# A change to a kernel

A Trainium2 kernel in raw Bass. Each change is traced through the code before it is run; then its result is given, and at the end why.

## The inputs

The reference program's inputs, by name, type and shape:

~~~text
x: float32 [12500, 16]
src: int32 [412500]
dst: int32 [412500]
edge_attr_8: float32 [412500, 8]
edge_weight1: float32 [412500, 1]
L0_gnn_edge_w: float32 [3, 8, 256]
L0_gnn_edge_b: float32 [3, 256]
L0_gnn_root_w: float32 [3, 16, 16]
L0_gnn_root_b: float32 [3, 16]
L0_gnn_bn_gamma: float32 [2, 16]
L0_gnn_bn_beta: float32 [2, 16]
L0_gnn_pred_w: float32 [16, 16]
L0_gnn_pred_b: float32 [16]
L1_gnn_W: float32 [16, 16]
L1_gnn_b: float32 [16]
~~~

## The kernel

This version passes the check below. Parts that the changes do not touch are left out, as marked.

~~~python
import numpy as np
import concourse.bass as bass
from concourse import mybir
from contextlib import ExitStack
F32, BF16, F16, I32 = mybir.dt.float32, mybir.dt.bfloat16, mybir.dt.float16, mybir.dt.int32
F32R = mybir.dt.float32r
ALU = mybir.AluOpType
ACT = mybir.ActivationFunctionType
AX = mybir.AxisListType
P = 128
N, D, EF, E, LAYERS = 12500, 16, 8, 412500, 3
FB = EF + 1
ROW = FB * D
NB = -(-N // P)
NPAD = NB * P
LAST = N - (NB - 1) * P
T = 26
CHUNKS = 124
STREAM = T * CHUNKS
EPAD = P * STREAM
SLOTS = 2
GB = 7
# ... lines 23 to 33 stand in the diff
HEAD = 4
W0, W1, W2 = 104, 64, 62
PE_EDGES = TP_KEYS * P
FAR = 2.0 ** 90
# ... lines 38 to 44 stand in the diff
        self.sem, self.n = sem, 0
def build(nc, io):
    ctx = ExitStack()
    def sb(name, shape, dt=F32):
        return ctx.enter_context(nc.sbuf_tensor(name, shape, dt))
    def sem(name):
        return Count(ctx.enter_context(nc.semaphore(name)))
    def slots(make, name, *a):
        return [make(f"{name}{s}", *a) for s in range(SLOTS)]
    with ctx:
        conv_table = nc.dram_tensor("conv_table", (NPAD, ROW), F32, kind="Internal").ap()
        max_table = nc.dram_tensor("max_table", (NPAD, D), F32, kind="Internal").ap()
        scanned = nc.dram_tensor("scanned", (EPAD, D), F32, kind="Internal").ap()
        key_rows = nc.dram_tensor("key_rows", (CHUNKS, 2, PE_EDGES), F16, kind="Internal").ap()
# ... lines 59 to 63 left out
        same_first = sb("same_first", [P, CHUNKS])
# ... lines 65 to 69 left out
        ident = sb("ident", [P, P])
        ones = sb("ones", [P, P])
        lanes = sb("lanes", [P, P])
        real = sb("real", [P, 1])
        conv_w = sb("conv_w", [GB * D + 1, GB * CW])
        lin_w = sb("lin_w", [GB * D + 1, 2, GB * D])
        gamma = sb("gamma", [P, LAYERS - 1, D])
        beta = sb("beta", [P, LAYERS - 1, D])
        ends_i = sb("ends_i", [P, NB], I32)
        rank = sb("rank", [P, 3, NB])
# ... lines 80 to 86 stand in the diff
        sink = sb("sink", [P, 1])
        edge_i = sb("edge_i", [P, 4], I32)
        edge_m = sb("edge_m", [P, 6])
        head_lo = sb("head_lo", [P, P])
        head_hi = sb("head_hi", [P, NB])
        head_lo_i = sb("head_lo_i", [P, 2], I32)
        row_i = sb("row_i", [D, 3, P], I32)
# ... lines 94 to 99 left out
        idx = slots(sb, "idx", [P, T], I32)
        G = slots(sb, "gathered", [P, T, ROW])
        attr_pair = sb("attr_pair", [P, SLOTS * T * EF])
        attr = [attr_pair[:, s * T * EF:(s + 1) * T * EF].rearrange("p (t f) -> p t f", f=EF) for s in range(SLOTS)]
        attr1 = [attr_pair[:, s * T:(s + 1) * T] for s in range(SLOTS)]
        pe_attr = slots(sb, "pe_attr", [P, TP_CONV, FB])
        msg = sb("msg", [P, D, T])
        flags = slots(sb, "flags", [P, D, T], BF16)
        run_pair = sb("run_pair", [P, SLOTS, T, D])
        run = [run_pair[:, s, :, :] for s in range(SLOTS)]
        parts = [sb(f"part{k}", [P, ZONES * NEAR, D], F32R) for k in range(2)]
        zone_lane = sb("zone_lane", [P, ZONES + 1])
        near_mask = sb("near_mask", [P, NEAR, D], BF16)
        key_pair = sb("key_pair", [P, SLOTS, 2, PE_EDGES], F16)
        keys, nears = ([key_pair[:, s, k, :] for s in range(SLOTS)] for k in range(2))
        apart = slots(sb, "apart", [P, PE_EDGES], F16)
# ... lines 116 to 122 stand in the diff
        hs = slots(sb, "hs", [P, GB * D + 1])
        hT = slots(sb, "hT", [GB * D + 1, P])
        rows = slots(sb, "rows", [P, GB, ROW])
        scan = [r[:, :, :].rearrange("p b c -> p (b c)")[:, 0:D * T].rearrange("p (d t) -> p d t", t=T) for r in rows]
        pT = [ctx.enter_context(nc.psum_tensor(f"pT{s}", [P, 512], F32)) for s in range(SLOTS)]
        pY = [ctx.enter_context(nc.psum_tensor(f"pY{s}", [P, 3, 512], F32)) for s in range(SLOTS)]
        pE = pY[0]
        pA = pT[1]
        pG = [b[:, 0:NEAR * D] for b in (pY[0][:, 2, :], pY[1][:, 0, :], pY[1][:, 1, :], pY[1][:, 2, :])]
# ... lines 132 to 148 left out
        s_rowsfree = slots(sem, "s_rowsfree")
        s_keys = sem("s_keys")
        s_hotk = slots(sem, "s_hotk")
        s_gath = sem("s_gath")
        s_pick = sem("s_pick")
        s_xt = sem("s_xt")
        s_xeT = sem("s_xeT")
# ... lines 156 to 162 stand in the diff
        s_a = sem("s_a")
        s_tab = sem("s_tab")
        s_out = sem("s_out")
        tick = {e: sem(f"s_tick_{e}") for e in ("pool", "act", "dve", "pe", "sp")}
        programs = {e: [] for e in ("sync", "gpsimd", "scalar", "vector", "tensor")}
        def on(engine):
            return programs[engine].append
        def gate(eng, who, s, value):
            eng.wait_ge(s.sem, value)
            if who in ("pool", "act", "sp"):
                eng.sem_inc(tick[who].sem, 1)
        def bump(s, n=1):
            s.n += n
            return s.n
        first_loads = [(node_id, io["node_id"]), (row_first, io["row_first"]), (dst, io["dst"]), (x, io["x"]),
                       (ident, io["ident"]), (conv_w, io["conv_w"][0])]
        loads = [(pe_src, io["pe_src"]), (src, io["src"]), (lanes, io["lanes"]),
                 (real, io["real"]), (lin_w, io["lin_w"]), (gamma, io["gamma"]), (beta, io["beta"]),
                 (edge_i, io["borders"]), (zone_lane, io["zone_lane"]), (near_mask, io["near_mask"]),
                 (row_i, io["borders_row"]), (edge_w, io["edge_w"][0])]
        def sync_start(e):
            for lot, s in ((first_loads, s_first), (loads, s_in)):
                for tile, ap in lot:
                    e.dma_start(tile[tuple(slice(None) for _ in tile.shape)], ap).then_inc(s.sem, 16)
        on("sync")(sync_start)
        bump(s_in, 16 * len(loads))
        IN_ALL = s_in.n
        FIRST_ALL = bump(s_first, 16 * len(first_loads))
        def step(e, ins):
            ins.then_inc(s_step.sem, 1)
            s_step.n += 1
            e.wait_ge(s_step.sem, s_step.n)
        def tt(e, out, a, b, op):
            return e.tensor_tensor(out, a, b, op)
        INIT_ALL = 3 + 3 * SLOTS
        zone_f = nears[0][0:CHUNKS, :]
        def vector_start(e):
            e.memset(ones[:, :], 1.0).then_inc(s_init.sem, 1)
            for s in range(SLOTS):
                e.memset(hs[s][:, :], 1.0).then_inc(s_init.sem, 1)
                e.memset(scan[s][:, :, :], 0.0).then_inc(s_init.sem, 1)
                e.memset(pe_attr[s][:, :, :], 1.0).then_inc(s_init.sem, 1)
                e.sem_inc(s_free[s].sem, 1)
                e.memset(parts[s][:, NB:ZONES * NEAR, :].bitcast(F32), 0.0)
# ... lines 207 to 209 left out
        def vector_same(e):
            step(e, e.memset(same[:, 0:1], 0.0))
            step(e, e.tensor_tensor(same[:, 1:STREAM], dst[:, 1:STREAM], dst[:, 0:STREAM - 1], ALU.is_equal))
            firsts = same[:, :].rearrange("p (c t) -> p c t", t=T)[:, :, 0]
            step(e, e.tensor_copy(same_first[:, :], firsts))
            e.memset(firsts, 0.0).then_inc(s_init.sem, 1)
        def vector_masks(e):
            e.wait_ge(s_in.sem, IN_ALL)
            first, last, prev_last, next_first = (edge_i[:, k:k + 1] for k in range(4))
            tt(e, edge_m[:, 0:1], first, prev_last, ALU.is_equal)
            tt(e, edge_m[:, 1:2], first, last, ALU.is_equal)
            step(e, tt(e, edge_m[:, 2:3], next_first, last, ALU.is_equal))
            step(e, tt(e, edge_m[:, 3:4], edge_m[:, 1:2], edge_m[:, 2:3], ALU.mult))
            step(e, e.tensor_scalar(edge_m[:, 4:5], edge_m[:, 3:4], -1.0, 1.0, ALU.mult, ALU.add))
            e.tensor_scalar(head_lo_i[:, 0:1], first, P - 1, None, ALU.bitwise_and)
            step(e, e.tensor_scalar(head_lo_i[:, 1:2], first, 7, None, ALU.logical_shift_right))
            step(e, e.tensor_copy(edge_m[:, 0:2], head_lo_i[:, 0:2]))
            step(e, e.tensor_scalar(head_lo[:, :], lanes[:, :], edge_m[:, 0:1], edge_m[:, 4:5],
                                    ALU.is_equal, ALU.mult))
            step(e, e.tensor_scalar(head_hi[:, :], lanes[:, 0:NB], edge_m[:, 1:2], None, ALU.is_equal))
            rf, rpl, rpf = (row_i[:, k, :] for k in range(3))
            tt(e, row_m[:, 0, :], rf, rpl, ALU.is_equal)
            step(e, tt(e, row_m[:, 1, :], rpf, rpl, ALU.is_equal))
            step(e, tt(e, row_m[:, 2, :], row_m[:, 0, :], row_m[:, 1, :], ALU.mult))
            e.tensor_scalar(row_m[:, 3, :], row_m[:, 0, :], BIG, -BIG, ALU.mult, ALU.add)
            step(e, e.tensor_scalar(row_m[:, 4, :], row_m[:, 2, :], BIG, -BIG, ALU.mult, ALU.add))
            step(e, e.tensor_scalar(zone_f, pe_src, float(NEAR * P), None, ALU.is_ge))
            for z in range(2, ZONES):
                step(e, e.scalar_tensor_tensor(zone_f, pe_src, float(z * NEAR * P), zone_f, ALU.is_ge, ALU.add))
            step(e, e.scalar_tensor_tensor(pe_tmp, zone_f, -float(NEAR * P), pe_src, ALU.mult, ALU.add))
            step(e, e.tensor_scalar(pe_tmp, pe_tmp, 7, None, ALU.logical_shift_right))
            step(e, e.tensor_copy(keys[1][0:CHUNKS, :], pe_tmp))
            step(e, e.tensor_scalar(pe_src, pe_src, P - 1, None, ALU.bitwise_and))
            e.scalar_tensor_tensor(keys[0][0:CHUNKS, :], zone_f, float(P), pe_src, ALU.mult,
# ... lines 244 to 246 left out
        def masks_and_keys():
            on("vector")(vector_masks)
            v = bump(s_v)
            def sync_keys(e):
                e.wait_ge(s_v.sem, v)
                for k, half in enumerate(keys):
                    e.dma_start(key_rows[:, k, :], half[0:CHUNKS, :]).then_inc(s_keys.sem, 16)
                e.wait_ge(s_keys.sem, 32)
            on("sync")(sync_keys)
        def credits(name, engine, counts):
            def f(e):
                for c in counts:
                    e.sem_inc(c.sem, 1)
            on(engine)(f)
            for c in counts:
                c.n = 1
        for c in s_free:
            c.n = 1
        credits("sp", "sync", [s_runfree] + s_rowsfree)
# ... lines 266 to 273 stand in the diff
        s_abs.n = 2
        credits("dve", "vector", s_rows)
        for c in s_rows:
            c.n = 1
        def spread(t):
            return t.unsqueeze(2).to_broadcast([P, NB, D])
        def norm_relu():
            a0 = s_a.n
            bump(s_a)
            bump(s_v)
            v0 = s_v.n
            def vec(e):
                step(e, e.tensor_reduce(stat[:, :], x[:, :, :], AX.X, ALU.add))
                step(e, e.tensor_scalar(stat[:, :], stat[:, :], 1.0 / D, None, ALU.mult))
                step(e, tt(e, h[:, :, :], x[:, :, :], spread(stat[:, :]), ALU.subtract))
                step(e, tt(e, tmp[:, :, :], h[:, :, :], h[:, :, :], ALU.mult))
                step(e, e.tensor_reduce(stat2[:, :], tmp[:, :, :], AX.X, ALU.add))
                e.tensor_scalar(stat2[:, :], stat2[:, :], 1.0 / D, LN_EPS, ALU.mult,
# ... lines 292 to 294 left out
                step(e, tt(e, tmp[:, :, :], h[:, :, :], spread(stat2[:, :]), ALU.mult))
# ... lines 296 to 302 left out
        def publish_h():
            bump(s_v)
            on("vector")(lambda e: e.memset(sink[:, :], 0.0).then_inc(s_v.sem, 1))
        def node_product(weights, width, out_fn, store, wait_weights=None):
# ... lines 307 to 309 left out
            per_bank = 512 // width if width * GB > 512 else GB
# ... lines 311 to 313 left out
            def act_stage(e, i, s):
                hf = h[:, :, :].rearrange("p b d -> p (b d)")
                e.copy(hs[s][:, 0:GB * D], hf[:, bass.ds((i * SLOTS + s) * GB * D, GB * D)]
                       ).then_inc(s_hs[s].sem, 1)
            def act_pair(e, i, more):
                for s in range(SLOTS):
# ... lines 320 to 323 left out
                    e.copy(hT[s][:, :], pT[s][0:GB * D + 1, 0:P]).then_inc(s_hT[s].sem, 1)
# ... lines 325 to 333 left out
            def pe_turn(e, i, s):
                gate(e, "pe", s_hs[s], i + (b["hs"][s] + 1))
                e.transpose(pT[s][0:GB * D + 1, 0:P], hs[s][:, :], ident[:, :]).then_inc(s_tr[s].sem, 1)
            def pe_pair(e, i, more):
                for s in range(SLOTS):
                    gate(e, "pe", s_hT[s], i + (b["hT"][s] + 1))
                    if more:
                        pe_turn(e, i + 1, s)
                    gate(e, "pe", s_rows[s], i + b["rows"][s])
                    for n, (k, m) in enumerate(pieces):
                        ins = e.matmul(pY[s][:, n, 0:m * width], hT[s][:, :],
                                       weights[:, k * width:(k + m) * width], start=True, stop=True)
                    ins.then_inc(s_mm[s].sem, 1)
            def pe(e):
                if wait_weights is not None:
                    e.wait_ge(wait_weights[0].sem, wait_weights[1])
                for s in range(SLOTS):
                    pe_turn(e, 0, s)
# ... lines 352 to 355 left out
            def vec(e):
                with e.Fori(0, GROUPS // SLOTS) as i:
                    for s in range(SLOTS):
# ... lines 359 to 361 left out
                        for n, (k, m) in enumerate(pieces):
                            ps = pY[s][:, n, 0:m * width].rearrange("p (b c) -> p b c", c=width)
                            ins = out_fn(e, s, ps, i * SLOTS + s, k, m)
                        ins.then_inc(s_rows[s].sem, 1)
            on("vector")(vec)
            if store:
                def sp(e):
                    with e.Fori(0, it) as i:
# ... lines 370 to 373 left out
                        for s in range(SLOTS):
                            gate(e, "sp", store_sems[s], i * 16 + 16)
                            e.sem_inc(s_rowsfree[s].sem, 1)
                    e.sem_inc(s_tab.sem, 1)
                on("sync")(sp)
                bump(s_tab)
            for cs in (s_hs, s_tr, s_hT, s_mm, s_rows) + ((s_rowsfree,) if store else ()):
                for c in cs:
                    bump(c, it)
        def pool_gather(name, table, width, steps, iters, ready):
            got = slots(sem, f"s_got_{name}")
            b_idx = [c.n for c in s_idx]
            def pool(e):
                for c, v in ready:
                    e.wait_ge(c.sem, v)
                with e.Fori(0, iters) as i:
                    for s in range(SLOTS):
                        gate(e, "pool", s_idx[s], i + (b_idx[s] + 1))
                        for t in range(steps):
                            e.indirect_dma_start(
                                out=G[s][:, t, 0:width], out_offset=None, in_=table[:, :],
                                in_offset=bass.IndirectOffsetOnAxis(ap=idx[s][:, t:t + 1], axis=0)
                            ).then_inc(got[s].sem, 16)
            on("gpsimd")(pool)
            for c in s_free + s_idx:
                bump(c, iters)
            return got
        def node_gather(name, indices, indices_ready, table, width, ready, vec_group):
            b_free = [c.n for c in s_free]
            iters = GROUPS // SLOTS
            def act(e):
                e.wait_ge(s_v.sem, indices_ready)
                with e.Fori(0, iters) as i:
                    for s in range(SLOTS):
                        gate(e, "act", s_free[s], i + b_free[s])
                        e.copy(idx[s][:, 0:GB], indices[:, bass.ds((i * SLOTS + s) * GB, GB)]
                               ).then_inc(s_idx[s].sem, 1)
            on("scalar")(act)
            got = pool_gather(name, table, width, GB, iters, ready)
            def vec(e):
                with e.Fori(0, iters) as i:
                    for s in range(SLOTS):
                        gate(e, "dve", got[s], (i + 1) * (16 * GB))
                        vec_group(e, i, s)
            on("vector")(vec)
        def load_keys(e, keyed, n):
            e.dma_start(key_pair[:, :, :, :].rearrange("p s k e -> p (s k e)"),
                        key_pairs[bass.ds(n, 1), :].to_broadcast([P, SLOTS * 2 * PE_EDGES])
                        ).then_inc(keyed.sem, 16)
        def hot_zones(e, n, s, zones, b_abs):
            at = n * (2 * ZONES) + (b_abs + zones[0] * 2)
            for k, z in enumerate(zones):
                gate(e, "act", s_abs, at + (k - 1))
                e.activation(apart[k][:, :], keys[s][:, :], ACT.Abs, bias=zone_lane[:, z:z + 1]
                             ).then_inc(s_abs.sem, 1)
            for k, z in enumerate(zones):
                gate(e, "act", s_abs, at + (k + 1))
                e.activation(hot_key[s][:, z, :], apart[k][:, :], ACT.Relu, bias=1.0, scale=-1.0
# ... lines 432 to 435 left out
        def hots_end(e, i, s, b_abs):
            hot_zones(e, i * SLOTS + s, s, (2, 3), b_abs)
            e.activation(not_near[s][:, :], nears[s][:, :], ACT.Abs,
                         bias=zone_lane[:, ZONES:ZONES + 1], scale=FAR).then_inc(s_hotk[s].sem, 1)
# ... lines 440 to 459 left out
        def edges(name, table, width, attr_dram, attr_width, ready, is_max, v_parts, keyed):
            tp = TP_MAX if is_max else TP_CONV
            tg = T - tp
            iters = CHUNKS // SLOTS
            first, last = (0, 0), (iters - 1, 1)
            b_free, b_run, b_hotk = ([c.n for c in cs] for cs in (s_free, s_run, s_hotk))
            b_rf = s_runfree.n
# ... lines 467 to 473 stand in the diff
                i, s = c
                return (i, 1) if s == 0 else (i + 1, 0)
            def number(c):
                return c[0] * SLOTS + c[1]
            pair = SLOTS * T * attr_width
            def load_attr(e, i):
                e.dma_start(attr_pair[:, 0:pair], attr_dram[:, bass.ds(i * pair, pair)]).then_inc(loaded.sem, 16)
            def sp_body(e, i, more_keys, more_attr):
                if more_attr:
                    gate(e, "sp", s_factors, i * SLOTS + (b_fac + SLOTS))
# ... lines 484 to 490 left out
                e.dma_start(scanned_rows[:, bass.ds(i * (SLOTS * T * D), SLOTS * T * D)],
                            run_pair[:, :, :, :].rearrange("p s t d -> p (s t d)")).then_inc(stored.sem, 16)
                gate(e, "sp", stored, i * 16 + 16)
                e.sem_inc(s_runfree.sem, 1)
            def sp(e):
# ... lines 496 to 498 left out
                with e.Fori(0, iters - 2) as i:
                    sp_body(e, i, True, True)
                sp_body(e, iters - 2, False, True)
                sp_body(e, iters - 1, False, False)
                e.sem_inc(s_tab.sem, 1)
            on("sync")(sp)
            bump(s_tab)
            def since_bank(j):
# ... lines 507 to 558 stand in the diff
                for s in range(SLOTS):
                    e.wait_ge(s_rows[s].sem, rows_taken[s])
                pe_hots(e, first)
                for j in range(HEAD):
                    pe_step(e, first, j)
                pe_body(e, first, (0, 1))
                with e.Fori(0, iters - 1) as i:
                    pe_body(e, (i, 1), (i + 1, 0))
# ... lines 567 to 590 stand in the diff
                e.copy(flags[s][:, :, :], same[:, bass.ds(number(c) * T, T)].unsqueeze(1).to_broadcast([P, D, T])
                       ).then_inc(s_flags[s].sem, 1)
            def act_store(e, c):
                i, s = c
                gate(e, "act", s_scan[s], i + (b_scan[s] + 1))
                gate(e, "act", s_runfree, i + b_rf)
                e.copy(run[s][:, :, :], scan[s][:, :, :].rearrange("p d t -> p t d")).then_inc(s_run[s].sem, 1)
# ... lines 598 to 607 stand in the diff
                    hots_end(e, *c3, b_abs)
            def act(e):
                e.wait_ge(s_init.sem, INIT_ALL + is_max)
                act_body(e, None, (0, 0), (1, 0))
                act_body(e, (0, 0), (0, 1), (1, 1))
                with e.Fori(1, iters - 1) as i:
                    act_body(e, (i - 1, 1), (i, 0), (i + 1, 0))
                    act_body(e, (i, 0), (i, 1), (i + 1, 1))
                act_body(e, (iters - 2, 1), (iters - 1, 0), None)
                act_body(e, (iters - 1, 0), last, None)
                act_store(e, last)
            on("scalar")(act)
            def pick(e, c, j):
                i, s = c
                gate(e, "dve", s_gath, number(c) * tp + (b_gath + j + 1))
                e.tensor_reduce(xe[s][:, j * D:(j + 1) * D], pG[j % BANKS].rearrange("p (r d) -> p d r", d=D),
# ... lines 624 to 640 stand in the diff
                n = number(c)
                marks = [0]
                g = G[s]
                def mark(ins):
                    ins.then_inc(s_step.sem, 1)
                    marks[0] += 1
                    return marks[0]
                def need(k):
                    gate(e, "dve", s_step, n * MARKS + (base[0] + k))
                def next_picks(*js):
                    for j in js:
                        if c1 is not None and j < tp:
                            pick(e, c1, j)
                def head_picks(*js):
                    for j in js:
                        if c2 is not None:
                            pick(e, c2, j)
                def pool_columns_read():
                    if c2 is not None:
                        indices(e, (i + 1, s))
                def first_row():
                    by, join = (ALU.add, ALU.max) if is_max else (ALU.mult, ALU.add)
                    return mark(e.scalar_tensor_tensor(msg[:, :, 0], scan[1 - s][:, :, T - 1],
# ... lines 664 to 668 left out
                gate(e, "dve", s_factors, n + (b_fac + 1))
                gate(e, "dve", got[s], i * (16 * tg) + 16 * tg)
                if is_max:
                    by = pA[:, 0:T].unsqueeze(2).to_broadcast([P, T, D])
                    m_g = mark(tt(e, rows_of(0, tg), g[:, 0:tg, 0:D], by[:, 0:tg, :], ALU.mult))
                    need(m_g)
                    pool_columns_read()
                    next_picks(4)
                    gate(e, "dve", s_pick, n * tp + (tp + b_pick))
                    m_p = mark(tt(e, rows_of(tg, T), xe[s][:, 0:tp * D].rearrange("p (t d) -> p t d", d=D),
                                  by[:, tg:T, :], ALU.mult))
                    next_picks(5)
                    need(m_p)
                    e.sem_inc(s_multiplied.sem, 1)
                else:
                    g4 = g[:, :, :].rearrange("p t (d f) -> p t d f", f=FB)
                    factors = pA[:, 0:tg * EF].rearrange("p (t f) -> p t f", f=EF)
                    def total(a, b):
                        return mark(e.tensor_reduce(
                            rows_of(a, b), g[:, a:b, :].rearrange("p t (d f) -> p t d f", f=FB), AX.X, ALU.add))
                    m_g = mark(tt(e, g4[:, 0:tg, :, 0:EF], g4[:, 0:tg, :, 0:EF],
                                  factors.unsqueeze(2).to_broadcast([P, tg, D, EF]), ALU.mult))
                    need(m_g)
                    m_tg = total(0, tg)
# ... lines 693 to 716 stand in the diff
            got = pool_gather(name, table, width, tg, iters, ready)
            def indices(e, c):
                i, s = c
                return e.tensor_scalar(idx[s][:, 0:tg], src[:, bass.ds(number(c) * T, tg)],
                                       0.0, None, ALU.add).then_inc(s_idx[s].sem, 1)
            def vec(e):
                base[0] = s_step.n
                for s in range(SLOTS):
                    e.wait_ge(s_free[s].sem, b_free[s])
# ... lines 726 to 733 stand in the diff
                    body(e, (i, 0), (i, 1), (i + 1, 0), got)
                    body(e, (i, 1), (i + 1, 0), (i + 1, 1), got)
                body(e, (iters - 1, 0), last, None, got)
                body(e, last, None, None, got)
                s_step.n += MARKS * CHUNKS
            on("vector")(vec)
            for cc in s_run + [s_runfree] + s_hotk + s_scan + s_flags:
# ... lines 741 to 753 stand in the diff
                step(e, e.tensor_copy(parts[0][:, 0:NB, :], h[:, :, :]))
                step(e, tt(e, tmp[:, :, :], h[:, :, :], parts[0][:, 0:NB, :].bitcast(F32), ALU.subtract))
                e.tensor_copy(parts[1][:, 0:NB, :], tmp[:, :, :]).then_inc(s_v.sem, 1)
            on("vector")(vec)
            return v
        def hand_over_vec():
            v = bump(s_v)
            on("vector")(lambda e: e.memset(sink[:, :], 0.0).then_inc(s_v.sem, 1))
            return v
        def last_of(e, level, width):
            r = rank[:, level, :]
            step(e, e.tensor_scalar(r, r, -1.0, 0.0, ALU.add, ALU.max))
            if level:
                step(e, e.scalar_tensor_tensor(r, rank[:, level - 1, :], float(width), r, ALU.mult, ALU.add))
        def compare(e, entries, blocks, nodes_of, out, room=0):
# ... lines 769 to 771 left out
            ins = tt(e, hit, entries, nodes_of.unsqueeze(2).to_broadcast(shape), ALU.is_le)
            return ins, lambda: e.tensor_reduce(out, hit, AX.X, ALU.add)
        HALF = NB // 2
        found = [k[:, :, :].rearrange("p t c -> p (t c)").bitcast(I32)[:, 0:HALF * W1] for k in G]
        def look_up_start():
            v = bump(s_v)
            per = NB // GROUPS * 2
            def vec(e):
                for b in range(0, NB, per):
                    first, count = compare(e, row_first[:, :].unsqueeze(1).to_broadcast([P, per, W0]), per,
                                           node_id[:, b:b + per], rank[:, 0, b:b + per])
                    step(e, first)
# ... lines 784 to 796 left out
        def look_up_pieces():
            v = bump(s_v)
            def vec(e):
                e.wait_ge(s_found.sem, 16 * NB)
                per = GB
                for k in range(NB // per):
                    b = k * per
                    rows_k = found[b // HALF].rearrange("p (b w) -> p b w", w=W1)[:, b % HALF:b % HALF + per, :]
                    first, count = compare(e, rows_k, per, node_id[:, b:b + per], rank[:, 1, b:b + per])
                    step(e, first)
# ... lines 807 to 811 left out
        def look_up_edges(pieces_ready):
            def chunk(e, i, s):
                cols = bass.ds((i * SLOTS + s) * GB, GB)
                rows_i = G[s][:, 0:GB, 0:W2].bitcast(I32)
                first, count = compare(e, rows_i, GB, node_id[:, cols], rank[:, 2, cols],
                                       s * GB * W2)
                first.then_inc(s_free[s].sem, 1)
# ... lines 819 to 823 left out
            v = bump(s_v)
# ... lines 825 to 830 left out
        def nodes(name, is_max, ends_ready):
            run_last = run[(CHUNKS - 1) % SLOTS]
            run_v = s_run[(CHUNKS - 1) % SLOTS].n
            tab = s_tab.n
            p0, v0 = s_p.n, s_v.n
            bump(s_p, 3)
            bump(s_v, 3)
            def vec_carry(e):
                e.wait_ge(s_run[(CHUNKS - 1) % SLOTS].sem, run_v)
                e.tensor_copy(state[:, :], run_last[:, T - 1, :]).then_inc(s_v.sem, 1)
                e.wait_ge(s_p.sem, p0 + 1)
                step(e, e.memset(state_row[:, 0:1], -BIG if is_max else 0.0))
                if is_max:
                    step(e, tt(e, state_row[:, 1:P], pT[0][0:D, 0:P - 1], row_m[:, 0, 1:P], ALU.mult))
                    step(e, tt(e, state_row[:, 1:P], state_row[:, 1:P], row_m[:, 3, 1:P], ALU.add))
                    step(e, e.tensor_tensor_scan(carry_row[:, :], row_m[:, 4, :], state_row[:, :], -BIG,
                                                 ALU.add, ALU.max))
                else:
                    step(e, tt(e, state_row[:, 1:P], pT[0][0:D, 0:P - 1], row_m[:, 0, 1:P], ALU.mult))
                    step(e, e.tensor_tensor_scan(carry_row[:, :], row_m[:, 2, :], state_row[:, :], 0.0,
                                                 ALU.mult, ALU.add))
                e.memset(sink[:, :], 0.0).then_inc(s_v.sem, 1)
                e.wait_ge(s_p.sem, p0 + 2)
                step(e, e.tensor_copy(carry[:, 0:D], pT[1][:, 0:D]))
                e.tensor_tensor(carry_hi[:, :, :], head_hi[:, :].unsqueeze(2).to_broadcast([P, NB, D]),
                                carry[:, 0:D].unsqueeze(1).to_broadcast([P, NB, D]),
                                ALU.mult).then_inc(s_v.sem, 1)
            on("vector")(vec_carry)
            rows_b = [c.n for c in s_rows]
            def pe(e):
                e.wait_ge(s_v.sem, v0 + 1)
                e.transpose(pT[0][0:D, 0:P], state[:, :], ident[:, :]).then_inc(s_p.sem, 1)
                e.wait_ge(s_v.sem, v0 + 2)
                e.transpose(pT[1][:, 0:D], carry_row[:, :], ident[0:D, 0:D]).then_inc(s_p.sem, 1)
# ... lines 865 to 881 left out
            def vec_fix(e):
# ... lines 883 to 888 left out
                if is_max:
                    step(e, e.tensor_scalar(stat[:, :], pY[0][:, 2, 0:NB], BIG, -BIG, ALU.mult, ALU.add))
                    for k in range(4):
                        ins = e.tensor_copy(tflat[:, k * w:(k + 1) * w], pY[k // 2][:, k % 2, 0:w])
                    step(e, ins)
                    step(e, tt(e, tmp[:, :, :], tmp[:, :, :], spread(stat[:, :]), ALU.add))
                    step(e, tt(e, agg[:, :, :], agg[:, :, :], tmp[:, :, :], ALU.max))
                else:
                    for k in range(4):
                        ins = tt(e, flat[:, k * w:(k + 1) * w], flat[:, k * w:(k + 1) * w],
                                 pY[k // 2][:, k % 2, 0:w], ALU.add)
                    step(e, ins)
            on("vector")(vec_fix)
        def batch_norm(layer):
            p0, v0, a0 = s_p.n, s_v.n, s_a.n
            bump(s_p, 2)
            bump(s_v, 3)
            bump(s_a)
            per_feature = "p b d -> p d b"
            def pads_to_zero(e, t):
                step(e, e.tensor_scalar(t[:, NB - 1, :], t[:, NB - 1, :], real[:, 0:1], None, ALU.mult))
            def over_blocks(t):
                return t.unsqueeze(1).to_broadcast([P, NB, D])
            def vec(e):
                step(e, tt(e, agg[:, :, :], agg[:, :, :], root[:, :, :], ALU.add))
# ... lines 914 to 917 left out
                step(e, e.tensor_scalar(bn[:, 1, :], pT[0][:, 0:D], 1.0 / N, None, ALU.mult))
                step(e, tt(e, agg[:, :, :], agg[:, :, :], over_blocks(bn[:, 1, :]), ALU.subtract))
                pads_to_zero(e, agg)
                step(e, tt(e, tmp[:, :, :], agg[:, :, :], agg[:, :, :], ALU.mult))
# ... lines 922 to 924 left out
                e.tensor_scalar(bn[:, 1, :], pT[0][:, 0:D], 1.0 / N, BN_EPS, ALU.mult, ALU.add
# ... lines 926 to 928 left out
                step(e, tt(e, bn[:, 3, :], bn[:, 3, :], gamma[:, layer, :], ALU.mult))
                step(e, tt(e, tmp[:, :, :], agg[:, :, :], over_blocks(bn[:, 3, :]), ALU.mult))
                step(e, tt(e, tmp[:, :, :], tmp[:, :, :], over_blocks(beta[:, layer, :]), ALU.add))
                step(e, e.tensor_scalar(h[:, :, :], tmp[:, :, :], 0.0, None, ALU.max))
            on("vector")(vec)
            def pe(e):
                for k in range(2):
                    e.wait_ge(s_v.sem, v0 + 1 + k)
                    e.matmul(pT[0][:, 0:D], ones[:, :], bn[:, 0, :], start=True, stop=True
# ... lines 938 to 947 left out
        for layer in range(LAYERS):
            if layer:
                prod = s_prod.n
                nxt = layer
                def load_w(e, prod=prod, nxt=nxt):
                    e.wait_ge(s_prod.sem, prod)
                    e.dma_start(conv_w[:, :], io["conv_w"][nxt]).then_inc(s_w.sem, 16)
                    e.dma_start(edge_w[:, :], io["edge_w"][nxt]).then_inc(s_w.sem, 16)
                on("sync")(load_w)
                bump(s_w, 32)
            def conv_out(e, s, ps, g, k, m):
                e.tensor_copy(rows[s][:, k:k + m, :], ps[:, :, 0:ROW])
                flat = root[:, :, :].rearrange("p b d -> p (b d)")
                return e.tensor_copy(flat[:, bass.ds(g * (GB * D) + k * D, m * D)].rearrange(
                    "p (b d) -> p b d", d=D), ps[:, :, ROW:CW])
# ... lines 963 to 970 left out
            edges(f"conv{layer}", conv_table, ROW, io["attr"], EF, [(s_tab, s_tab.n)], False,
# ... lines 972 to 979 left out
            else:
                def last_relu(e):
                    step(e, tt(e, agg[:, :, :], agg[:, :, :], root[:, :, :], ALU.add))
# ... lines 983 to 1003 left out
        def to_max(e):
            e.tensor_scalar(same_first[:, :], same_first[:, :], BIG, -BIG, ALU.mult, ALU.add)
            step(e, e.tensor_scalar(same[:, :], same[:, :], BIG, -BIG, ALU.mult, ALU.add))
            e.sem_inc(s_init.sem, 1)
# ... lines 1008 to 1022 left out
        block = ctx.enter_context(nc.Block())
# ... lines 1024 to 1028 left out
        attach(block.sync, "sync")
        attach(block.gpsimd, "gpsimd")
        attach(block.scalar, "scalar")
        attach(block.vector, "vector")
        attach(block.tensor, "tensor")
def kernel(**inputs):
# ... lines 1035 to 1041 left out
    def diagonal(n, blocks, width, bias):
        out = np.zeros((n * D + 1, n * width), np.float32)
        for b in range(n):
            out[b * D:(b + 1) * D, b * width:(b + 1) * width] = blocks
            out[n * D, b * width:(b + 1) * width] = bias
        return out
    f = {k: np.asarray(v) for k, v in inputs.items()}
    dst = streams(f["dst"], NPAD - 1)
    first, last = dst[:, 0], dst[:, -1]
    none = np.full(1, -1, dst.dtype)
    prev_last, prev_first = np.concatenate([none, last[:-1]]), np.concatenate([none, first[:-1]])
    next_first = np.concatenate([first[1:], none])
    x = np.zeros((NPAD, D), np.float32)
    x[:N] = f["x"]
    conv_w, edge_w = [], []
    for layer in range(LAYERS):
        ew = f["L0_gnn_edge_w"][layer].reshape(EF, D, D).transpose(1, 2, 0)
        eb = f["L0_gnn_edge_b"][layer].reshape(D, D, 1)
        rows = np.concatenate([ew, eb], axis=2).reshape(D, ROW)
# ... lines 1061 to 1067 stand in the diff
    arrays = {
        "src": streams(f["src"], 0), "dst": dst, "attr": streams(f["edge_attr_8"], 0),
        "weight": streams(f["edge_weight1"], 0),
        "x": x.reshape(NB, P, D).transpose(1, 0, 2),
        "ident": np.eye(P, dtype=np.float32),
        "node_id": (order[:, None] + P * np.arange(NB)).astype(np.float32),
        "row_first": np.broadcast_to(dst.reshape(-1)[::W1 * W2], (P, W0)),
        "pieces": dst.reshape(-1)[::W2].reshape(W0, W1),
        "edge_w": np.stack(edge_w),
        "zone_lane": -np.concatenate([order[:, None] + P * np.arange(ZONES), FAR * order[:, None]], axis=1
                                     ).astype(np.float32),
        "near_mask": -np.eye(P, NEAR, dtype=np.float32).astype(mybir.dt.np(BF16))[:, :, None].repeat(D, 2),
        "pe_src": streams(f["src"], 0).reshape(P, CHUNKS, T)[:, :, T - TP_KEYS:].transpose(1, 2, 0).reshape(
            CHUNKS, PE_EDGES),
# ... lines 1082 to 1086 left out
        "borders": np.stack([first, last, prev_last, next_first], axis=1),
        "borders_row": np.broadcast_to(np.stack([first, prev_last, prev_first]), (D, 3, P)),
# ... lines 1089 to 1095 left out
    got = _run(nc, [arrays], core_ids=[0]).results[0]["out"]
    return np.asarray(got).transpose(1, 0, 2).reshape(NPAD, D)[:N]
~~~

## The check

Each version is built for the chip and then run in the instruction-level simulator with its race detector on. The run must end, and the outputs must be finite and agree with the reference within bounds. A version can fail by a data race, a semaphore race, a deadlock, NaN or inf, wrong values, a read of memory that it has not written, or a refusal by the build. The simulator fills memory that was never written with NaN and refuses most reads of bytes that still belong to an earlier tile. The race detector takes semaphore waits and drains, with what follows from them, as order. Queue order serves between TensorE's matmuls and transposes, except in the row-tile case below; on another engine it does not order a compute instruction's write after an earlier compute instruction's read, whatever the distance. It also counts as data races, when nothing orders them, two engines on one PSUM bank and 32-partition quadrant, reads included; two matmuls from different row tiles of one tiling mode into one bank and quadrant; and two Pool instructions in which different Q7 cores both read or both write the same 16 partitions, the cores being counted from each operand's start partition. A wait on an engine's compute instruction covers its earlier compute instructions. Most reads of SBUF or PSUM bytes last written under another tensor's name are refused, padding included.

## Change 1, to the kernel above

~~~diff
--- before.py
+++ after.py
@@ -23,11 +23,12 @@
 GROUPS = NB // GB
 CW = ROW + D
 PER_BANK = 512 // CW
-TP_CONV, TP_MAX = 10, 11
+TP_CONV, TP_MAX = 5, 6
 TP_KEYS = max(TP_CONV, TP_MAX)
-TH = TP_CONV // 2
-LOTS = ((0, TH), (TH, TP_CONV))
-PIECES = [(k, min(3, TH - k)) for k in range(0, TH, 3)]
+PIECES = [(k, min(3, TP_CONV - k)) for k in range(0, TP_CONV, 3)]
+PACE_CONV = {4: (0, 2), 0: (4, 6), 1: (8, 10), "w0": 12, 2: (13, 15), "w1": 16, 3: (17, 19)}
+PACE_MAX = {4: (0, 2), 5: (3, 5), 0: (7, 8), 1: (10, 12), 2: (13, 15), 3: (17, 18)}
+HALF_TILE = 5
 ZONES = 4
 NEAR = 25
 BANKS = 4
@@ -38,7 +39,7 @@
 BIG = 1.5e38
 LN_EPS = BN_EPS = 1e-5
 assert EPAD >= E and E > (P - 1) * STREAM and GROUPS * GB == NB and GROUPS % SLOTS == 0
-assert CHUNKS % SLOTS == 0 and CHUNKS <= P and ZONES * NEAR >= NB and TH * D <= P and 2 * TH == TP_CONV >= HEAD + 5
+assert CHUNKS % SLOTS == 0 and CHUNKS <= P and ZONES * NEAR >= NB and TP_CONV * D <= P and HEAD < TP_CONV < TP_MAX == HEAD + 2
 assert W0 * W1 * W2 == EPAD and STREAM % W2 == 0
 class Count:
     def __init__(self, sem):
@@ -80,7 +81,7 @@
         rank_i = sb("rank_i", [P, NB], I32)
         node_id = sb("node_id", [P, NB])
         row_first = sb("row_first", [P, W0], I32)
-        edge_w = sb("edge_w", [TH * D, TH * ROW])
+        edge_w = sb("edge_w", [TP_CONV * D, TP_CONV * ROW])
         stat = sb("stat", [P, NB])
         stat2 = sb("stat2", [P, NB])
         bn = sb("bn", [P, 4, D])
@@ -116,7 +117,7 @@
         hot_key = slots(sb, "hot_key", [P, ZONES, PE_EDGES], F32R)
         not_near = slots(sb, "not_near", [P, PE_EDGES], BF16)
         xe = slots(sb, "xe", [P, TP_KEYS * D])
-        xeT = sb("xeT", [TH * D, P])
+        xeT = sb("xeT", [TP_CONV * D, P])
         dst = G[1][:, :, :].rearrange("p t c -> p (t c)")[:, 0:STREAM].bitcast(I32)
         pe_src, pe_tmp = (t[0:CHUNKS, :, :].rearrange("p b d -> p (b d)")[:, 0:PE_EDGES].bitcast(I32)
                           for t in (agg, tmp))
@@ -156,7 +157,6 @@
         s_prod = sem("s_prod")
         s_abs = sem("s_abs")
         s_factors = sem("s_factors")
-        s_pe_factors = sem("s_pe_factors")
         s_multiplied = sem("s_multiplied")
         s_v = sem("s_v")
         s_p = sem("s_p")
@@ -266,8 +266,8 @@
         credits("pe", "tensor", s_tr + s_mm + [s_prod])
         credits("dve", "vector", [s_pick] * BANKS)
         s_pick.n = BANKS
-        credits("dve", "vector", [s_multiplied] * 2)
-        s_multiplied.n = 2
+        credits("dve", "vector", [s_multiplied])
+        s_multiplied.n = 1
         credits("dve", "vector", s_scan)
         credits("act", "scalar", s_run)
         credits("act", "scalar", [s_abs] * 2)
@@ -467,7 +467,8 @@
             b_scan, b_flags = ([c.n for c in cs] for cs in (s_scan, s_flags))
             b_gath, b_pick, b_xt, b_xeT, b_prod, b_abs = (
                 c.n for c in (s_gath, s_pick, s_xt, s_xeT, s_prod, s_abs))
-            b_fac, b_pefac, b_mul = s_factors.n, s_pe_factors.n, s_multiplied.n
+            b_fac, b_mul = s_factors.n, s_multiplied.n
+            pace = PACE_MAX if is_max else PACE_CONV
             loaded = sem(f"s_attr_{name}")
             stored = sem(f"s_stored_{name}")
             def after(c):
@@ -507,52 +508,57 @@
                 if j >= BANKS:
                     return BANKS
                 return tp + j - max(k for k in range(tp) if k % BANKS == j)
-            def pe_step(e, c, j):
+            def pe_pace(e, c1, landed):
+                i, s = c1
+                if landed:
+                    gate(e, "pe", got[s], i * (16 * tg) + 16 * landed)
+            def pe_step(e, c, j, c1=None):
                 i, s = c
                 bank = j % BANKS
                 at = (TP_KEYS - tp + j) * P
                 gate(e, "pe", s_pick, number(c) * tp + (b_pick + j - since_bank(j) + 1))
-                for z in range(ZONES):
-                    for k, part in enumerate(parts):
-                        e.matmul(pG[bank], hot_key[s][:, z, at:at + P],
-                                 part[:, z * NEAR:(z + 1) * NEAR, :], start=(z == 0 and k == 0), stop=False)
+                for n in range(2 * ZONES):
+                    if c1 is not None and n in (0, HALF_TILE):
+                        pe_pace(e, c1, pace[j][n // HALF_TILE])
+                    z, k = n // 2, n % 2
+                    e.matmul(pG[bank], hot_key[s][:, z, at:at + P],
+                             parts[k][:, z * NEAR:(z + 1) * NEAR, :], start=(n == 0), stop=False)
                 e.matmul(pG[bank], not_near[s][:, at:at + P], near_mask[:, :, :],
                          start=False, stop=True).then_inc(s_gath.sem, 1)
-            def pe_turn(e, c, half):
+            def pe_turn(e, c):
                 if is_max:
                     return
-                a, b = LOTS[half]
-                gate(e, "pe", s_pick, number(c) * tp + (b + b_pick))
-                e.transpose(pT[0][0:TH * D, 0:P], xe[c[1]][:, a * D:b * D], ident[:, :]).then_inc(s_xt.sem, 1)
-            def pe_product(e, c, half):
+                gate(e, "pe", s_pick, number(c) * tp + (tp + b_pick))
+                e.transpose(pT[0][0:tp * D, 0:P], xe[c[1]][:, 0:tp * D], ident[:, :]).then_inc(s_xt.sem, 1)
+            def pe_product(e, c, q):
                 if is_max:
                     return
-                gate(e, "pe", s_xeT, number(c) * 2 + (half + 1 + b_xeT))
-                gate(e, "pe", s_multiplied, number(c) * 2 + (half + b_mul))
-                for q, (k, m) in enumerate(PIECES):
-                    ins = e.matmul(pE[:, q, 0:m * ROW], xeT[:, :], edge_w[:, k * ROW:(k + m) * ROW],
-                                   start=True, stop=True)
-                ins.then_inc(s_prod.sem, 1)
+                k, m = PIECES[q]
+                if q == 0:
+                    gate(e, "pe", s_xeT, number(c) + (1 + b_xeT))
+                    gate(e, "pe", s_multiplied, number(c) + b_mul)
+                pe_pace(e, c, pace[f"w{q}"])
+                ins = e.matmul(pE[:, q, 0:m * ROW], xeT[:, :], edge_w[:, k * ROW:(k + m) * ROW],
+                               start=True, stop=True)
+                if q == len(PIECES) - 1:
+                    ins.then_inc(s_prod.sem, 1)
             def pe_hots(e, c):
                 gate(e, "pe", s_hotk[c[1]], c[0] + (b_hotk[c[1]] + 1))
             def pe_body(e, c1, c2):
-                for j in range(HEAD, HEAD + 3):
-                    pe_step(e, c1, j)
-                pe_turn(e, c1, 0)
-                pe_step(e, c1, HEAD + 3)
-                pe_product(e, c1, 0)
-                for j in range(HEAD + 4, tp):
-                    pe_step(e, c1, j)
+                for j in range(HEAD, tp):
+                    pe_step(e, c1, j, c1)
                 if c2 is not None:
                     pe_hots(e, c2)
-                    for j in range(2):
-                        pe_step(e, c2, j)
-                pe_turn(e, c1, 1)
+                    pe_step(e, c2, 0, c1)
+                pe_turn(e, c1)
                 if c2 is not None:
-                    pe_step(e, c2, 2)
+                    pe_step(e, c2, 1, c1)
+                pe_product(e, c1, 0)
+                if c2 is not None:
+                    pe_step(e, c2, 2, c1)
                 pe_product(e, c1, 1)
                 if c2 is not None:
-                    pe_step(e, c2, 3)
+                    pe_step(e, c2, 3, c1)
             rows_taken = [c.n for c in s_rows]
             def pe(e):
                 e.wait_ge(s_v.sem, v_parts)
@@ -567,24 +573,21 @@
                     pe_body(e, (i + 1, 0), (i + 1, 1))
                 pe_body(e, last, None)
             on("tensor")(pe)
-            def act_turn(e, c, half):
+            def act_turn(e, c):
                 if is_max:
                     return
-                gate(e, "act", s_xt, number(c) * 2 + (half + 1 + b_xt))
-                gate(e, "act", s_prod, number(c) * 2 + (half + b_prod))
-                e.copy(xeT[:, :], pT[0][0:TH * D, 0:P]).then_inc(s_xeT.sem, 1)
+                gate(e, "act", s_xt, number(c) + (1 + b_xt))
+                gate(e, "act", s_prod, number(c) + b_prod)
+                e.copy(xeT[:, :], pT[0][0:tp * D, 0:P]).then_inc(s_xeT.sem, 1)
             def act_factors(e, c):
                 i, s = c
                 gate(e, "act", loaded, i * 16 + 16)
+                gate(e, "act", s_multiplied, number(c) + b_mul)
                 if is_max:
-                    gate(e, "act", s_multiplied, number(c) + b_mul)
                     e.copy(pA[:, 0:T], attr1[s]).then_inc(s_factors.sem, 1)
                 else:
-                    gate(e, "act", s_multiplied, number(c) * 2 + (b_mul - 1))
-                    e.copy(pe_attr[s][:, :, 0:EF], attr[s][:, tg:T, :]).then_inc(s_pe_factors.sem, 1)
-                    gate(e, "act", s_multiplied, number(c) * 2 + b_mul)
-                    e.copy(pA[:, 0:tg * EF], attr[s][:, 0:tg, :].rearrange("p t f -> p (t f)")
-                           ).then_inc(s_factors.sem, 1)
+                    e.copy(pA[:, 0:tg * EF], attr[s][:, 0:tg, :].rearrange("p t f -> p (t f)"))
+                    e.copy(pe_attr[s][:, :, 0:EF], attr[s][:, tg:T, :]).then_inc(s_factors.sem, 1)
             def act_flags(e, c):
                 i, s = c
                 gate(e, "act", s_scan[s], i + b_scan[s])
@@ -598,10 +601,9 @@
             def act_body(e, c, c1, c3):
                 act_factors(e, c1)
                 act_flags(e, c1)
-                act_turn(e, c1, 0)
+                act_turn(e, c1)
                 if c is not None:
                     act_store(e, c)
-                act_turn(e, c1, 1)
                 if c3 is not None:
                     gate(e, "act", s_gath, number(c1) * tp + (tp + b_gath))
                     hots_begin(e, keyed, *c3, b_abs)
@@ -624,17 +626,14 @@
                                 AX.X, ALU.max).then_inc(s_pick.sem, 1)
             MARKS = 3 if is_max else 4
             base = [0]
-            def lot_product(e, c, half):
+            def lot_product(e, c):
                 i, s = c
-                if half == 0:
-                    gate(e, "dve", s_pe_factors, number(c) + (b_pefac + 1))
-                gate(e, "dve", s_prod, number(c) * 2 + (half + 1 + b_prod))
+                gate(e, "dve", s_prod, number(c) + (1 + b_prod))
                 g4 = G[s][:, :, :].rearrange("p t (d f) -> p t d f", f=FB)
                 for q, (k, m) in enumerate(PIECES):
-                    at = LOTS[half][0] + k
-                    ins = tt(e, g4[:, tg + at:tg + at + m, :, :],
+                    ins = tt(e, g4[:, tg + k:tg + k + m, :, :],
                              pE[:, q, 0:m * ROW].rearrange("p (t d f) -> p t d f", d=D, f=FB),
-                             pe_attr[s][:, at:at + m, :].unsqueeze(2).to_broadcast([P, m, D, FB]), ALU.mult)
+                             pe_attr[s][:, k:k + m, :].unsqueeze(2).to_broadcast([P, m, D, FB]), ALU.mult)
                 ins.then_inc(s_multiplied.sem, 1)
             def body(e, c, c1, c2, got):
                 i, s = c
@@ -693,24 +692,18 @@
                     need(m_tg)
                     pool_columns_read()
                     next_picks(4)
-                    lot_product(e, c, 1)
-                    next_picks(5)
-                    gate(e, "dve", s_multiplied, n * 2 + (b_mul + 2))
+                    lot_product(e, c)
+                    gate(e, "dve", s_multiplied, n + (b_mul + 1))
                     m_tp = total(tg, T)
                     need(m_tp)
                 e.sem_inc(s_free[s].sem, 1)
                 m_f = first_row()
-                next_picks(6)
                 need(m_f)
                 gate(e, "dve", s_flags[s], i + (b_flags[s] + 1))
                 gate(e, "dve", s_run[s], i + b_run[s])
                 e.tensor_tensor_scan(flat(scan[s]), flat(flags[s]), flat(msg), 0.0,
                                      ALU.add if is_max else ALU.mult,
                                      ALU.max if is_max else ALU.add).then_inc(s_scan[s].sem, 1)
-                next_picks(7, 8)
-                if not is_max and c1 is not None:
-                    lot_product(e, c1, 0)
-                next_picks(*range(9, tp))
                 head_picks(0, 1, 2, 3)
                 gate(e, "dve", s_scan[s], i + (b_scan[s] + 1))
                 assert marks[0] == MARKS
@@ -726,8 +719,6 @@
                     indices(e, (0, s))
                 for j in range(tp):
                     pick(e, (0, 0), j)
-                    if j == 8 and not is_max:
-                        lot_product(e, first, 0)
                 for j in range(HEAD):
                     pick(e, (0, 1), j)
                 with e.Fori(0, iters - 1) as i:
@@ -741,13 +732,12 @@
                 bump(cc, iters)
             bump(s_abs, CHUNKS * ZONES * 2)
             bump(s_factors, CHUNKS)
-            bump(s_multiplied, CHUNKS if is_max else 2 * CHUNKS)
+            bump(s_multiplied, CHUNKS)
             for cc in (s_gath, s_pick):
                 bump(cc, CHUNKS * tp)
             if not is_max:
                 for cc in (s_xt, s_xeT, s_prod):
-                    bump(cc, 2 * CHUNKS)
-                bump(s_pe_factors, CHUNKS)
+                    bump(cc, CHUNKS)
         def parts_of_h():
             v = bump(s_v)
             def vec(e):
@@ -1061,7 +1051,7 @@
         block = np.concatenate([rows, f["L0_gnn_root_w"][layer]], axis=1)
         bias = np.concatenate([np.zeros(ROW, np.float32), f["L0_gnn_root_b"][layer]])
         conv_w.append(diagonal(GB, block, CW, bias))
-        edge_w.append(diagonal(TH, block[:, :ROW], ROW, bias[:ROW])[:-1])
+        edge_w.append(diagonal(TP_CONV, block[:, :ROW], ROW, bias[:ROW])[:-1])
     lin_w = np.stack([diagonal(GB, f["L0_gnn_pred_w"], D, f["L0_gnn_pred_b"]),
                       diagonal(GB, f["L1_gnn_W"].T, D, f["L1_gnn_b"])], axis=1)
     order = np.arange(P)
~~~

### Trace

1. The hunks in order.
 - Constants: TP_CONV 10→5, TP_MAX 11→6, so TP_KEYS=6, PE_EDGES=768, tg=21 (conv) and 20 (max). PIECES over 5 is [(0,3),(3,2)]. PACE_CONV, PACE_MAX and HALF_TILE are new; the assert is rewritten.
 - `edge_w` and `xeT` are sized by TP_CONV*D=80.
 - `s_pe_factors` goes; `s_multiplied` gets one credit.
 - `edges` bases: `b_pefac` goes, `pace` comes in.
 - PE: `pe_pace` waits on `got[s]`; turn and product run once per chunk; `pe_body` is reordered.
 - ACT: one `act_turn`; both attr copies come before `s_factors`.
 - DVE: `lot_product` runs once per chunk; picks are rearranged; bumps change.
 - Host: `edge_w` uses TP_CONV.

2. Assert and shapes. 80<=128, 4<5<6==4+2, 4*25>=98: it holds. Piece widths are 3*144=432 and 2*144=288 columns, under 512, in pY[0] banks 0 and 1; pG[0] is bank 2. The conv key offset at j=4 is (6-5+4)*128=640, ending at 768. pA takes 21*8=168 fp32, inside one bank. `dst` in G[1] needs 3224 words of 3744. SBUF use shrinks.

3. Pick gates. For conv, `since_bank` is 1,5,5,5 for j=0..3. Step (n,0) waits 5n+b_pick, so pick 4 of chunk n-1, the last user of bank 0, is done. Step (n,1) waits 5n-3+b_pick, which is pick 1 of chunk n-1. Step (n,4) waits 5n+1+b_pick, its own pick 0. For max the values are 2,2,6,6; step (n,1) waits 6n+b_pick, which covers pick 5. Every bank reuse is behind its reader.

4. `s_multiplied`: does the single credit fit? b_mul=1 at the first conv. ACT waits n+1 before writing pA and pe_attr for chunk n, and PE waits n+1 before pE. `lot_product(n)` raises it to n+2, and DVE waits `n + (b_mul + 1)` before `total(tg, T)`. m_g's read of pA was completed by `need(m_g)` before that increment. Max uses `sem_inc` after `need(m_p)`. The bump of CHUNKS fits both kinds.

5. The removed `s_pe_factors` wait: who orders pe_attr? `e.copy(pe_attr[s]...)` carries the `s_factors` increment and follows the pA copy on ACT; a wait on it covers the earlier copy. DVE waits n+b_fac+1 before m_g, hence before `lot_product`. SP's attr reload waits on the same semaphore. The ones column was set by memset.

6. xeT and pT[0]. Transpose n+1 follows `pe_product(n, 0)` on PE, which waited for `s_xeT` of n, so ACT has read pT[0]. ACT overwrites xeT after `s_prod` n+b_prod, raised by the second piece of chunk n-1. xe[s] for chunk n+2 is picked after DVE waited for `s_prod` of n, past the transpose. Marks are 4 for conv (m_g, m_tg, m_tp, m_f) and 3 for max, matching MARKS.

7. Can the PE stall on `got` for ever? At the start the vector program writes idx for chunks 0 and 1 before its picks, so the gathers for chunk 0 run without PE. The largest landed value is 19 of 21 (conv) and 18 of 20 (max). In a middle trip, gather(c+1) needs indices issued in body(c-1) at `pool_columns_read()`, before `next_picks(4)`. PE body c+1 then needs pick 4 of c+1 from body(c), whose earlier waits are on gathers and factors. `head_picks` at the end of body(c) need PE step 3 after the product of c+1, whose `s_multiplied` came from body(c). On the last trip c2 is None and only step 4, the turn and the products run. No cycle shows in the printed lines.

8. What can meet the new PE waits? `gate(e, "pe", got[s], i * (16 * tg) + 16 * landed)` is met part-way through a batch. Pool issues, per slot turn, 21 `indirect_dma_start(...).then_inc(got[s].sem, 16)` with no wait between them. At i=0, s=0 PE step 4 waits 32 in its second half, then 64, 96, 128, 160, 192 at "w0", up to 304. All 21 DMAs add to the same semaphore and may be in flight together. The Trainium skill's page on DMA says nothing orders DMAs across the 16 engines, that completion is not FIFO, and that with two in flight on one semaphore early increments of a later one can fill the count. So 32 can be met by gathers 0 and 1, by others, or by portions of many.

9. Does any line make those increments ordered? The pool loop waits only on `s_idx[s]` before the 21 issues. The DVE wait, `i * (16 * tg) + 16 * tg`, takes the full sum and is unambiguous; IN_ALL, 16*NB and s_keys 32 are likewise full sums. The pace waits are the printed ones that stop inside a batch. PE reads no gathered bytes behind them, so values cannot go wrong; that makes it no data race, but it remains a wait that different increments can meet. Its presence does not depend on the schedule: conv chunk 0 already contains several.

10. Remaining places. `got` is assigned later in `edges` than `pe_pace`, but the program functions run when attached, so the closure is bound. The key lookups are present: conv j 0..4, w0, w1; max j 0..5. The wait inside a matmul group alters no flag: start at n==0, stop at the near_mask matmul.

11. Weighing. Shapes, banks, credits, bases and the wait graph close. The one open fault is the partial wait on `got[s]` over unordered gather DMAs, met in the first conv layer. The forecast is a semaphore race there. The doubt is whether the detector takes gathers on one Pool queue as ordered in their increments; if so, the version should pass.

Verdict before the run: it fails with a semaphore race (chance of passing: 36 in 100).

### Result

The version failed with a semaphore race.

~~~text
SemaphoreRace: PE (I-5391) waits for semaphore $155 s_got_conv00 >= 32, which can be met by Pool (I-832) (incremented it to 16), Pool (I-835) (incremented it to 32) and also by Pool (I-874) (incremented it to 240), Pool (I-877) (incremented it to 256): on hardware the wait may pass after either.
~~~

## Trying a fix

Steps 8 and 9 found it: `pe_pace` waits for 32 on `s_got_conv00`, which I-832 and I-835 can fill but also I-874 and I-877. Each pace point needs its own full sum, so every lot of gathers gets a semaphore, leaving the gathers concurrent.

~~~diff
--- before.py
+++ after.py
@@ -30,4 +30,6 @@
 PACE_MAX = {4: (0, 2), 5: (3, 5), 0: (7, 8), 1: (10, 12), 2: (13, 15), 3: (17, 18)}
 HALF_TILE = 5
+CUTS_CONV, CUTS_MAX = (sorted({v for p in q.values() for v in np.atleast_1d(p).tolist()} - {0})
+                       for q in (PACE_CONV, PACE_MAX))
 ZONES = 4
 NEAR = 25
@@ -158,4 +160,5 @@
         s_abs = sem("s_abs")
         s_factors = sem("s_factors")
+        s_land = [slots(sem, f"s_land{k}_") for k in range(max(len(CUTS_CONV), len(CUTS_MAX)))]
         s_multiplied = sem("s_multiplied")
         s_v = sem("s_v")
@@ -381,5 +384,5 @@
                 for c in cs:
                     bump(c, it)
-        def pool_gather(name, table, width, steps, iters, ready):
+        def pool_gather(name, table, width, steps, iters, ready, cuts=()):
             got = slots(sem, f"s_got_{name}")
             b_idx = [c.n for c in s_idx]
@@ -391,8 +394,10 @@
                         gate(e, "pool", s_idx[s], i + (b_idx[s] + 1))
                         for t in range(steps):
+                            k = sum(cut <= t for cut in cuts)
+                            cue = s_land[k][s] if k < len(cuts) else got[s]
                             e.indirect_dma_start(
                                 out=G[s][:, t, 0:width], out_offset=None, in_=table[:, :],
                                 in_offset=bass.IndirectOffsetOnAxis(ap=idx[s][:, t:t + 1], axis=0)
-                            ).then_inc(got[s].sem, 16)
+                            ).then_inc(cue.sem, 16)
             on("gpsimd")(pool)
             for c in s_free + s_idx:
@@ -470,4 +475,12 @@
             b_fac, b_mul = s_factors.n, s_multiplied.n
             pace = PACE_MAX if is_max else PACE_CONV
+            cuts = CUTS_MAX if is_max else CUTS_CONV
+            lots = [b - a for a, b in zip([0] + cuts, cuts)]
+            rest = tg - cuts[-1]
+            b_land = [[c.n for c in cs] for cs in s_land]
+            def await_lot(e, who, c, k):
+                i, s = c
+                full = 16 * lots[k]
+                gate(e, who, s_land[k][s], i * full + (b_land[k][s] + full))
             loaded = sem(f"s_attr_{name}")
             stored = sem(f"s_stored_{name}")
@@ -510,7 +523,6 @@
                 return tp + j - max(k for k in range(tp) if k % BANKS == j)
             def pe_pace(e, c1, landed):
-                i, s = c1
                 if landed:
-                    gate(e, "pe", got[s], i * (16 * tg) + 16 * landed)
+                    await_lot(e, "pe", c1, cuts.index(landed))
             def pe_step(e, c, j, c1=None):
                 i, s = c
@@ -667,5 +679,7 @@
                     return msg[:, :, a:b].rearrange("p d t -> p t d")
                 gate(e, "dve", s_factors, n + (b_fac + 1))
-                gate(e, "dve", got[s], i * (16 * tg) + 16 * tg)
+                for k in range(len(lots)):
+                    await_lot(e, "dve", c, k)
+                gate(e, "dve", got[s], i * (16 * rest) + 16 * rest)
                 if is_max:
                     by = pA[:, 0:T].unsqueeze(2).to_broadcast([P, T, D])
@@ -708,5 +722,5 @@
                 gate(e, "dve", s_scan[s], i + (b_scan[s] + 1))
                 assert marks[0] == MARKS
-            got = pool_gather(name, table, width, tg, iters, ready)
+            got = pool_gather(name, table, width, tg, iters, ready, cuts)
             def indices(e, c):
                 i, s = c
@@ -734,4 +748,7 @@
             bump(s_factors, CHUNKS)
             bump(s_multiplied, CHUNKS)
+            for k, lot in enumerate(lots):
+                for c in s_land[k]:
+                    bump(c, 16 * lot * iters)
             for cc in (s_gath, s_pick):
                 bump(cc, CHUNKS * tp)
~~~

Every wait now takes the whole of its lot. The slot's next gathers follow the DVE waits on all lots, hence the counted increments. Both kinds have 11 cuts and a rest of 2, so 22 semaphores serve every layer through their bases. The risks are the semaphore total, of which left-out lines likely take a share, the extra DVE wait values, and a fault the race hid. The wait graph gains no edge, so passing is likelier than not. Chance of passing: 77 in 100.

The patched version passed the check.

The run confirms that whole-lot waits remove the race and that the 22 semaphores fit; the patched version was not run on a chip. The patch cures the fault: all 11 pace points and the concurrent gathers stay, and no order is added between gathers. It gives up the single wait of the DVE on a chunk's gathers, now 12 waits. The forecast's share for left-out lines was a guess about the semaphore total.

## Why change 1 failed

The deciding rule is on the Trainium skill's page on DMA: nothing orders DMAs across the 16 engines, so those in flight on one semaphore can fill each other's count. On a DMA completion semaphore, an increment that a wait did not count is safe only when it is ordered after that wait or after the increments counted.

Before the change PE did not wait on `got[s]`, and the DVE took the full sum.

By the code only the checker objects. PE reads no gathered bytes behind the wait, and the DVE still waited for the full `i * (16 * tg) + 16 * tg`. On a chip an early pass would shift timing (not run).

The trace in hindsight. Steps 8 and 9 decided it, and both hold. Step 7's sentence on the last trip fits the conv layers only: for max, steps 4 and 5 run, and the turn and the products return at once.

The result settles step 11's doubt: the detector does not take gathers on one Pool queue as ordered in their increments. The closures of steps 4 to 7 were not contradicted. The patched version keeps those lines, save the wait on `got[s]` in `pe_pace` that step 7 weighs and the DVE wait on the full sum, which becomes one full-sum wait per lot and one for the rest.

Step 9's "16*NB" names a wait whose issuing lines are left out, and step 10's account of when the programs are attached rests partly on left-out lines.

To carry over. When a change adds a wait on a DMA completion semaphore, check that every increment which the wait does not count is ordered after the wait or after the increments that it counts. A value part-way through a batch of gathers in flight together does not say which have landed, and the check refuses such a wait even if it only paces an engine.
